# Streamed cross-attention, depthwise convolution and a mixture of ten experts

A Trainium2 kernel in raw Bass, and a series of changes to it. Each change is traced through the code, then its result is given.

The kernel runs attention of 256 tokens over 25088 keys in 28 groups of 896, then a 21-tap depthwise convolution, then ten experts, five of them on gathered rows. Most operands are split into fp16 high and low parts, the scalar engine usually writing the high part and the vector or GpSimd engine the low part, and the tensor engine usually sums three products of them. In a group the scores occupy PSUM banks 0 to 3, the transposed probabilities banks 4 and 5, and the value products banks 6 and 7. The vector engine keeps the running maximum, denominator and accumulator, and the sync engine loads context and weights. Every order between engines comes from explicit semaphore counts, such as `s_pe` for finished tensor-engine stages and `s_ev` for vector-engine results.

## The inputs

The reference program's inputs, by name, type and shape:

~~~text
x: float32 [1, 256, 512]
ctx_1024: float32 [1, 25088, 512]
L0_xattn_Wk: float32 [512, 512]
L0_xattn_Wv: float32 [512, 512]
L0_xattn_bv: float32 [512]
L0_xattn_Wq: float32 [512, 512]
L0_xattn_bq: float32 [512]
L0_xattn_Wo: float32 [512, 512]
L0_xattn_bo: float32 [512]
L0_attn_W1: float32 [512, 512]
L0_attn_W2: float32 [512, 512]
L0_attn_bias: float32 [512]
L0_attn_embeddings_table: float32 [21, 512]
L0_ffn_router_w: float32 [8, 512]
L0_ffn_expert_bias: float32 [8]
L0_ffn_w1: float32 [8, 1024, 512]
L0_ffn_w3: float32 [8, 1024, 512]
L0_ffn_w2: float32 [8, 512, 1024]
L0_ffn_sw1: float32 [2, 1024, 512]
L0_ffn_sw3: float32 [2, 1024, 512]
L0_ffn_sw2: float32 [2, 512, 1024]
~~~

## The kernel

This version passes the check below. Parts that the changes do not touch are left out, as marked.

~~~python
from contextlib import ExitStack
import math
import concourse.bass as bass
from concourse import mybir
P = 128
F32 = mybir.dt.float32
F16 = mybir.dt.float16
U32 = mybir.dt.uint32
ALU = mybir.AluOpType
ACT = mybir.ActivationFunctionType
AX = mybir.AxisListType
D = 512
DC = D // P
TOK = 256
TB = TOK // P
KEYS = 25088
KT = 7
GK = KT * P
NG = KEYS // GK
HALF = GK // 2
PAIRS = 4
TAPS = 21
SPLIT_TAP = 10
PE_TAPS = [(3, j) for j in range(1, TAPS)] + [(2, j) for j in range(SPLIT_TAP, TAPS)]
NE = 8
NS = 2
NX = NS + NE
ND = NS + 3
NC = NX - ND
HID = 1024
HB = HID // P
HH = HID // 2
PIECE = 2048
PIECES = 3 * 4096 // PIECE
SC = 1.0 / math.sqrt(D)
LN_P = 12 * math.log(2.0)
WSC = 64.0
EPS = 1e-5
def need(eng, sem, count):
    if not (isinstance(count, int) and count <= 0):
        eng.wait_ge(sem, count)
def perceiver_kernel(nc, x, ctx_nat, ctx_t, wmats, bq, bv, bo, bias, table, router, ebias, wexp, out):
    with ExitStack() as keep:
        def sb(name, shape, dt, stack=keep):
            return stack.enter_context(nc.sbuf_tensor(name, shape, dt))
        def sem(name):
            return keep.enter_context(nc.semaphore(name))
# ... lines 48 to 158 left out
        ps = keep.enter_context(nc.psum_tensor("ps", [P, 8, 512], F32))
        psS = ps[:, 0:4, :]
        psT = ps[:, 4:6, :]
        psO = ps[:, 6:8, :]
        def cols(bank):
            return ps[:, bank:bank + 2, :].rearrange("p a (b t) -> p (a b) t", t=TOK)
        def square(m):
            parts = wts[:, m].rearrange("p c n -> p (c n)").bitcast(F16).rearrange("p (s c n) -> p s c n", s=2, n=D)
            return parts[:, 0], parts[:, 1]
        landing = [wraw[:, k] for k in range(4)] + [wraw4[:], wraw5[:]]
        def w13(t, par, m):
            return t[:, par, 2 * m:2 * m + 2, :].rearrange("p a (c h) -> p (a c) h", h=HID)
        def w2(t, par):
            return t[:, par, 4:6, :].rearrange("p a (c n) -> p (a c) n", n=D)
# ... lines 173 to 208 left out
        s_hiN = sem("s_hiN")
        s_loN = sem("s_loN")
        s_S = sem("s_S")
        s_cm = sem("s_cm")
        s_mx = sem("s_mx")
        s_ref = sem("s_ref")
        s_alpha = sem("s_alpha")
        s_exp = sem("s_exp")
        s_T = sem("s_T")
        s_pth = sem("s_pth")
        s_ptl = sem("s_ptl")
        s_PV = sem("s_PV")
        s_acc = sem("s_acc")
# ... lines 222 to 260 left out
        PAIR_TILES = [(0, 2), (2, 4), (4, 6), (6, 7)]
        tok_view = lambda a: a.rearrange("o (b p) d -> p (o b) d", p=P)
        H_DONE = 1 + 2 * (TAPS - 1) + SPLIT_TAP
# ... lines 264 to 274 left out
            def load_t(g, slot):
                sp.dma_start(rawT[:, slot], ctx_t[g]).then_inc(s_rawT[slot], 16)
            def load_n(g, slot):
                sp.dma_start(rawN[:, slot], ctx_nat[g]).then_inc(s_rawN[slot], 16)
            def split_t(count):
                sp.wait_ge(s_hiT, 4 * count)
                sp.wait_ge(s_loT, 4 * count)
            def split_n(count):
                sp.wait_ge(s_hiN, 4 * count)
                sp.wait_ge(s_loN, 4 * count)
# ... lines 285 to 297 left out
            def load_square(m):
                if m > 0:
                    sp.wait_ge(s_sql, m)
                sp.dma_start(land[:], wmats[2 + m]).then_inc(s_land, 16)
# ... lines 302 to 318 left out
            def load_piece(expert, k):
                sp.dma_start(landing[k], wexp[expert, :, k * PIECE:(k + 1) * PIECE]).then_inc(s_wraw[k], 16)
# ... lines 321 to 346 left out
        def _(pool):
# ... lines 348 to 351 left out
            nc.gpsimd.iota(iota8[:], pattern=[[1, NE]], base=0, channel_multiplier=0,
                           allow_small_or_imprecise_dtypes=True).then_inc(s_iota, 1)
            nc.gpsimd.memset(comb[:, :, 0:NS], 1.0 / (WSC * WSC)).then_inc(s_iota, 1)
            nc.gpsimd.iota(iota_s[:], pattern=[[1, P]], base=0, channel_multiplier=0,
                           allow_small_or_imprecise_dtypes=True).then_inc(s_iota, 1)
            nc.gpsimd.memset(ones16[:], 1.0).then_inc(s_iota, 1)
            pool.wait_ge(s_iota, 4)
# ... lines 359 to 364 left out
            for b in range(TB):
                nc.gpsimd.tensor_tensor(x1[:, b], x_sb[:, b], bo_b[:], ALU.add).then_inc(s_res, 1)
            for n, (c, j) in enumerate(PE_TAPS):
                if n > 0:
# ... lines 369 to 373 left out
                pool.wait_ge(s_diag, 3 * n + 2)
                nc.gpsimd.tensor_tensor(diagl[:, n], dtap[:], diagh[:, n], ALU.subtract).then_inc(s_diag, 1)
            for h in (1, 0):
                pool.wait_ge(s_xph, 2 - h)
                nc.gpsimd.tensor_tensor(xpl[:, 2 * h:2 * h + 2, TAPS - 1:], xpad[:, 2 * h:2 * h + 2, TAPS - 1:],
                                        xph[:, 2 * h:2 * h + 2, TAPS - 1:], ALU.subtract).then_inc(s_xpl, 1)
            for b in range(TB):
                pool.wait_ge(s_norm, 2 * TB)
                nc.gpsimd.tensor_tensor(x1[:, b], x1[:, b], bias_b[:], ALU.add).then_inc(s_res, 1)
            for n, c in enumerate((0, 1, 3)):
                pool.wait_ge(s_hth, n + 1)
                nc.gpsimd.tensor_tensor(t1l[:, c], t1[:, c], t1h[:, c], ALU.subtract).then_inc(s_htl, 1)
        @block.scalar
        def _(act):
            def root(m):
                act.wait_ge(s_var, m + 1)
                nc.scalar.activation(std[:, m % TB:m % TB + 1], var_e[:, m % TB:m % TB + 1], ACT.Sqrt)\
                    .then_inc(s_std, 1)
            def hi_t(g, par, c):
                nc.scalar.activation(cTh[:, par, c], rawT[:, par, c], ACT.Copy).then_inc(s_hiT, 1)
            def hi_n(par, j):
                a, b = PAIR_TILES[j]
                nc.scalar.activation(cNh[:, par, a:b], rawN[:, par, a:b], ACT.Copy).then_inc(s_hiN, 1)
            def landed(sems, g, par):
                act.wait_ge(sems[par], (g - par) * 8 + 16)
            def softmax(n, par):
                act.wait_ge(s_ref, 2 * n + 2)
                need(act, s_acc, 2 * n - 2)
                nc.scalar.activation(alpha[:, par, :], dm[:, par, :], ACT.Exp, scale=SC).then_inc(s_alpha, 1)
                need(act, s_T, PAIRS * n)
                for b in range(TB):
                    nc.scalar.activation(prob[:, b].rearrange("p (h k) -> p h k", h=2), psS[:, 2 * b:2 * b + 2, 0:HALF],
                                         ACT.Exp, bias=nb[:, par, b:b + 1], scale=SC,
                                         accum_out=rs[:, par, b:b + 1]).then_inc(s_exp, 1)
            def prob_hi(g, j):
                a, b = PAIR_TILES[j]
                act.wait_ge(s_T, PAIRS * g + j + 1)
                nc.scalar.activation(pTh[:, a:b], psT[:, j % 2, 0:(b - a) * TOK].rearrange("p (a t) -> p a t", t=TOK),
                                     ACT.Copy).then_inc(s_pth, 1)
            root(0)
            root(1)
            act.wait_ge(s_pe, 2)
            nc.scalar.activation(xnT[:, 2:4], cols(4)[:, 2:4], ACT.Copy).then_inc(s_eva, 1)
            landed(s_rawT, 0, 0)
            for c in range(DC):
                hi_t(0, 0, c)
            act.wait_ge(s_small, 16 * 7)
            act.wait_ge(s_pe, 4)
            for c in (2, 3):
                last = nc.scalar.activation(qpT[:, c], cols(6)[:, c], ACT.Identity, bias=bq_sb[:, c:c + 1])
            last.then_inc(s_eva, 1)
            for h in range(2):
                act.wait_ge(s_pe, 5 + h)
                nc.scalar.activation(qTh[:, 2 * h:2 * h + 2], cols(4)[:, 2 * h:2 * h + 2], ACT.Copy).then_inc(s_qh, 1)
            landed(s_rawN, 0, 0)
            for j in range(PAIRS):
                hi_n(0, j)
            landed(s_rawT, 1, 1)
            for c in range(DC):
                hi_t(1, 1, c)
            softmax(0, 0)
            def square_hi(m):
                if m < 2:
                    act.wait_ge(s_pe, 6)
                act.wait_ge(s_land, 16 * m + 16)
                nc.scalar.activation(square(m)[0], land[:], ACT.Copy, scale=WSC).then_inc(s_sqh, 1)
            def step(g, par, more_t=True, more=True):
                need(act, s_PV, 2 * g)
                for j in (0, 1):
                    prob_hi(g, j)
                if more_t:
                    landed(s_rawT, g + 2, par)
                    act.wait_ge(s_S, 2 * g + 2)
                    for c in range(DC):
                        hi_t(g + 2, par, c)
                for j in (2, 3):
                    prob_hi(g, j)
                if more:
                    landed(s_rawN, g + 1, 1 - par)
                    for j in (0, 1):
                        hi_n(1 - par, j)
                    softmax(g + 1, 1 - par)
                    for j in (2, 3):
                        hi_n(1 - par, j)
# ... lines 458 to 469 left out
            def split_hi(e, par, k):
                act.wait_ge(s_wraw[k], 16 * e + 16)
                nc.scalar.activation(wh[:, par, k], landing[k], ACT.Copy, scale=WSC).then_inc(s_whi, 1)
            act.wait_ge(s_PV, 2 * NG)
            split_hi(0, 0, 0)
            for h in range(2):
                act.wait_ge(s_pe, 7 + h)
                nc.scalar.activation(t1h[:, 2 * h:2 * h + 2], cols(0)[:, 2 * h:2 * h + 2], ACT.Copy).then_inc(s_eva, 1)
            split_hi(0, 0, 1)
            split_hi(0, 0, 2)
            for c in range(DC):
                act.wait_ge(s_pe, 9 + c // 2)
                nc.scalar.activation(xph[:, c, TAPS - 1:], cols(2)[:, c], ACT.Identity, bias=bv_sb[:, c:c + 1],
                                     scale=1.0 / WSC).then_inc(s_zh, 1)
            split_hi(0, 0, 3)
            root(2)
            root(3)
            act.wait_ge(s_pe, 14)
            nc.scalar.activation(xpad[:, 2:4, TAPS - 1:], cols(0)[:, 2:4], ACT.Copy).then_inc(s_x3, 1)
            act.wait_ge(s_x3, 1)
# ... lines 490 to 508 left out
            def silu(i, slot):
                act.wait_ge(s_H, i + 1)
                need(act, s_h, i - 1)
                nc.scalar.activation(sil[:, slot % 2], ps[:, slot, 0:TOK], ACT.Silu, scale=1.0 / WSC).then_inc(s_sil, 1)
            def hidden_hi(i, slot):
                act.wait_ge(s_h, i + 1)
                need(act, s_h2, i - 3)
                nc.scalar.activation(hh[:, slot], hf[:, slot % 2], ACT.Copy).then_inc(s_hh, 1)
            def gathered_rows(r, bank_h, bank_l):
                act.wait_ge(s_xg, r + 1)
                nc.scalar.activation(xgh[:], ps[:, bank_h, :].rearrange("p (c t) -> p c t", t=P), ACT.Copy)\
                    .then_inc(s_xgh, 1)
                nc.scalar.activation(xgl[:], ps[:, bank_l, :].rearrange("p (c t) -> p c t", t=P), ACT.Copy)\
                    .then_inc(s_xgl, 1)
# ... lines 523 to 542 left out
            def gathered(r):
                e, par = ND + r, (ND + r) % 2
                def half(h):
                    act.wait_ge(s_c1, 2 * r + h + 1)
                    need(act, s_cp, 2 * (r - 1) + h + 1)
                    nc.scalar.activation(csil[:, h], ps[:, 2 * h, :], ACT.Silu, scale=1.0 / WSC).then_inc(s_csil, 1)
                def hidden(h):
                    act.wait_ge(s_cT, 2 * r + h + 1)
                    nc.scalar.activation(chh[:, 4 * h:4 * h + 4], ps[:, 4 + h, :].rearrange("p (c t) -> p c t", t=P),
                                         ACT.Copy).then_inc(s_chh, 1)
                def split(k):
                    if r < NC - 1:
                        split_hi(e + 1, 1 - par, k)
                if r == 0:
                    act.wait_ge(s_h2, HB * ND)
                else:
                    act.wait_ge(s_cY, r)
                split(0)
                split(1)
                half(0)
                split(2)
                split(3)
                hidden(0)
                split(4)
                half(1)
                split(5)
                hidden(1)
                if r < NC - 1:
                    gathered_rows(r + 1, 4, 7)
                act.wait_ge(s_cY, r + 1)
                nc.scalar.activation(yh[:], ps[:, 6, :], ACT.Copy, scale=1.0 / WSC).then_inc(s_yh, 1)
            for r in range(NC):
                gathered(r)
        @block.vector
        def _(dve):
            V = nc.vector
            steps = [0]
            def done(ins):
                steps[0] += 1
                ins.then_inc(s_dve, 1)
                dve.wait_ge(s_dve, steps[0])
            def norm(m, blocks, src, dst):
                for b in blocks:
                    last = V.bn_stats(stats[:, b], src[:, b])
                done(last)
                for b in blocks:
                    last = V.bn_aggr(mv[:, b], stats[:, b])
                done(last)
                for b in blocks:
                    V.tensor_scalar(var_e[:, b:b + 1], mv[:, b, 1:2], EPS, None, ALU.add).then_inc(s_var, 1)
                dve.wait_ge(s_std, m + len(blocks))
                for b in blocks:
                    last = V.reciprocal(rstd[:, b:b + 1], std[:, b:b + 1])
                done(last)
                for b in blocks:
                    V.tensor_scalar(dst[:, b], src[:, b], mv[:, b, 0:1], rstd[:, b:b + 1],
                                    ALU.subtract, ALU.mult).then_inc(s_norm, 1)
            def lo_t(g, par, c):
                dve.wait_ge(s_hiT, 4 * g + c + 1)
                V.tensor_tensor(cTl[:, par, c], rawT[:, par, c], cTh[:, par, c], ALU.subtract).then_inc(s_loT, 1)
            def lo_n(g, par, j):
                a, b = PAIR_TILES[j]
                dve.wait_ge(s_hiN, 4 * g + j + 1)
                V.tensor_tensor(cNl[:, par, a:b], rawN[:, par, a:b], cNh[:, par, a:b], ALU.subtract).then_inc(s_loN, 1)
            def reference_max(n, par):
                for b in range(TB):
                    dve.wait_ge(s_S, 2 * n + b + 1)
                    V.tensor_reduce(cm[:, b:b + 1], psS[:, 2 * b:2 * b + 2, 0:HALF], AX.XY, ALU.max).then_inc(s_cm, 1)
                dve.wait_ge(s_cm, 2 * n + 2)
                V.tensor_tensor(mx[:, par], mx[:, 1 - par], cm[:], ALU.max).then_inc(s_mx, 1)
                dve.wait_ge(s_mx, n + 1)
                V.tensor_scalar(nb[:, par], mx[:, par], -SC, LN_P, ALU.mult, ALU.add).then_inc(s_ref, 1)
                V.tensor_tensor(dm[:, par], mx[:, 1 - par], mx[:, par], ALU.subtract).then_inc(s_ref, 1)
            def prob_lo(g, j):
                a, b = PAIR_TILES[j]
                dve.wait_ge(s_pth, PAIRS * g + j + 1)
                V.tensor_tensor(pTl[:, a:b], psT[:, j % 2, 0:(b - a) * TOK].rearrange("p (a t) -> p a t", t=TOK),
                                pTh[:, a:b], ALU.subtract).then_inc(s_ptl, 1)
            def accumulate(g, par):
                dve.wait_ge(s_exp, 2 * g + 2)
                need(dve, s_den, 2 * g)
                for b in range(TB):
                    V.scalar_tensor_tensor(den[:, b:b + 1], den[:, b:b + 1], alpha[:, par, b:b + 1],
                                           rs[:, par, b:b + 1], ALU.mult, ALU.add).then_inc(s_den, 1)
                need(dve, s_acc, 2 * g)
                for b in range(TB):
                    dve.wait_ge(s_PV, 2 * g + b + 1)
                    V.scalar_tensor_tensor(acc[:, b], acc[:, b], alpha[:, par, b:b + 1], psO[:, b],
                                           ALU.mult, ALU.add).then_inc(s_acc, 1)
            V.memset(mx[:], -1e30).then_inc(s_init, 1)
            V.memset(den[:], 0.0).then_inc(s_init, 1)
            V.memset(acc[:], 0.0).then_inc(s_init, 1)
            dve.wait_ge(s_x, 16)
            norm(0, (0, 1), x_sb, xn)
            dve.wait_ge(s_pe, 1)
            V.tensor_copy(xnT[:, 0:2], cols(4)[:, 0:2]).then_inc(s_ev, 1)
            dve.wait_ge(s_small, 16 * 7)
            dve.wait_ge(s_pe, 3)
            for c in (0, 1):
                last = V.tensor_scalar(qpT[:, c], cols(6)[:, c], bq_sb[:, c:c + 1], None, ALU.add)
            last.then_inc(s_ev, 1)
            for c in range(DC):
                lo_t(0, 0, c)
            for h in range(2):
                dve.wait_ge(s_qh, h + 1)
                V.tensor_tensor(qTl[:, 2 * h:2 * h + 2], cols(4)[:, 2 * h:2 * h + 2], qTh[:, 2 * h:2 * h + 2],
                                ALU.subtract).then_inc(s_ql, 1)
            for j in range(PAIRS):
                lo_n(0, 0, j)
            dve.wait_ge(s_init, 3)
            reference_max(0, 0)
            for c in range(DC):
                lo_t(1, 1, c)
            def step(g, par, more_t=True, more=True):
                for j in (0, 1):
                    prob_lo(g, j)
                if more_t:
                    for c in (0, 1, 2):
                        lo_t(g + 2, par, c)
                for j in (2, 3):
                    prob_lo(g, j)
                if more_t:
                    lo_t(g + 2, par, 3)
                if more:
                    reference_max(g + 1, 1 - par)
                    for j in range(PAIRS):
                        lo_n(g + 1, 1 - par, j)
                accumulate(g, par)
            def square_lo(m):
                dve.wait_ge(s_sqh, m + 1)
                hi, lo = square(m)
                V.scalar_tensor_tensor(lo.rearrange("p c n -> p (c n)"), land[:].rearrange("p c n -> p (c n)"), WSC,
                                       hi.rearrange("p c n -> p (c n)"), ALU.mult, ALU.subtract).then_inc(s_sql, 1)
            step(0, 0)
            square_lo(0)
# ... lines 678 to 686 left out
            step(NG - 1, 1, more_t=False, more=False)
            def split_lo(e, par, k, a=0, b=PIECE):
                n = PIECES * e + k
                dve.wait_ge(s_whi, n + 1)
                last = V.scalar_tensor_tensor(wl[:, par, k, a:b], landing[k][:, a:b], WSC, wh[:, par, k, a:b],
                                              ALU.mult, ALU.subtract)
                if b == PIECE:
                    last.then_inc(s_wlo, 1)
            dve.wait_ge(s_den, 2 * NG)
            done(V.reciprocal(rden[:], den[:]))
            dve.wait_ge(s_acc, 2 * NG)
            for b in range(TB):
                V.tensor_scalar(acc[:, b], acc[:, b], rden[:, b:b + 1], None, ALU.mult).then_inc(s_ev, 1)
            dve.wait_ge(s_PV, 2 * NG)
            V.memset(xpad[:, :, 0:TAPS - 1], 0.0)
            V.memset(xph[:, :, 0:TAPS - 1], 0.0)
            V.memset(xpl[:, :, 0:TAPS - 1], 0.0).then_inc(s_zero, 1)
            for h in range(2):
                dve.wait_ge(s_eva, 3 + h)
                V.tensor_tensor(t1l[:, 2 * h:2 * h + 2], cols(0)[:, 2 * h:2 * h + 2], t1h[:, 2 * h:2 * h + 2],
                                ALU.subtract).then_inc(s_ev, 1)
            for k in range(2):
                split_lo(0, 0, k)
            for c in range(DC):
                dve.wait_ge(s_zh, 2 * (c // 2) + 2)
                V.tensor_scalar(t2[:, c], cols(2)[:, c], 1.0 / WSC, bv_sb[:, c:c + 1], ALU.mult, ALU.add)\
                    .then_inc(s_x3d, 1)
                if c % 2 == 1:
                    dve.wait_ge(s_x3d, c + 1)
                    V.tensor_tensor(xpl[:, c - 1:c + 1, TAPS - 1:], t2[:, c - 1:c + 1], xph[:, c - 1:c + 1, TAPS - 1:],
                                    ALU.subtract).then_inc(s_zl, 1)
            split_lo(0, 0, 2)
            dve.wait_ge(s_res, TB)
            for b in range(TB):
                dve.wait_ge(s_pe, 11 + b)
                last = V.scalar_tensor_tensor(x1[:, b], ps[:, 4 + b, :], 1.0 / WSC, x1[:, b], ALU.mult, ALU.add)
            done(last)
            norm(TB, (0, 1), x1, acc)
            dve.wait_ge(s_pe, 13)
            V.tensor_copy(xpad[:, 0:2, TAPS - 1:], cols(0)[:, 0:2]).then_inc(s_ev, 1)
            dve.wait_ge(s_ev, 7)
            dve.wait_ge(s_x3, 1)
            dve.wait_ge(s_zero, 1)
            order_dve = [(c, j) for j in range(1, TAPS) for c in (0, 1)]
            order_dve += [(2, j) for j in range(1, TAPS) if (2, j) not in PE_TAPS]
            step_of = {}
            for n, (c, j) in enumerate(order_dve):
# ... lines 734 to 741 left out
                step_of[c] = n + 2
            dve.wait_ge(s_pe, 16)
            dve.wait_ge(s_zero, step_of[2])
            V.scalar_tensor_tensor(t1[:, 2], ps[:, 7, 0:TOK], 1.0 / WSC, t1[:, 2], ALU.mult, ALU.add)\
                .then_inc(s_zero, 1)
            dve.wait_ge(s_hth, 4)
            V.tensor_tensor(t1l[:, 2], t1[:, 2], t1h[:, 2], ALU.subtract).then_inc(s_ht2, 1)
            split_lo(0, 0, 3)
            dve.wait_ge(s_res, 2 * TB)
            for b in range(TB):
                dve.wait_ge(s_pe, 17 + b)
                last = V.scalar_tensor_tensor(macc[:, b], ps[:, 2 + b, :], 1.0 / WSC, x1[:, b], ALU.mult, ALU.add)
            done(last)
            norm(2 * TB, (0, 1), macc, acc)
            for h in range(2):
                dve.wait_ge(s_xh, h + 1)
                V.tensor_tensor(xTl[:, 2 * h:2 * h + 2], cols(6)[:, 2 * h:2 * h + 2], xTh[:, 2 * h:2 * h + 2],
                                ALU.subtract).then_inc(s_xl, 1)
            V.tensor_copy(t2[:], cols(6)).then_inc(s_ev, 1)
            split_lo(0, 0, 4)
            split_lo(0, 0, 5)
            def route_top():
                dve.wait_ge(s_pe, 21)
                for b in range(TB):
                    last = V.tensor_tensor(logits[:, b], ps[:, 6, NE * b:NE * b + NE], ebias_b[:], ALU.add)
# ... lines 767 to 769 left out
                done(last)
                V.tensor_tensor(pr[:, :, 0:1], top[:, :, 1:2], top[:, :, 0:1], ALU.subtract).then_inc(s_gap, 1)
                for b in range(TB):
                    last = V.max_index(topi[:, b], top[:, b], logits[:, b])
# ... lines 774 to 804 left out
            def route_mine():
                V.tensor_scalar(mine16[:], comb[:, :, ND:NX], 0.0, None, ALU.is_gt).then_inc(s_mine, 1)
                V.tensor_scalar(mine[:], comb[:, :, ND:NX], 0.0, None, ALU.is_gt).then_inc(s_mine, 1)
                dve.wait_ge(s_mine, 2)
                done(V.tensor_scalar(comb[:, :, ND:NX], comb[:, :, ND:NX], WSC, None, ALU.mult))
# ... lines 810 to 818 left out
            def route_places_t():
                dve.wait_ge(s_placeT, 1)
                V.tensor_copy(placeT[:, 0:4], ps[:, 6, :].bitcast(F16).rearrange("p (r t) -> p r t", t=TOK))\
                    .then_inc(s_placed, 1)
                V.tensor_copy(placeT[:, 4], ps[:, 7, 0:TOK // 2].bitcast(F16)).then_inc(s_placed, 1)
            def rows_lo():
                dve.wait_ge(s_xnh, 1)
                V.tensor_tensor(xnl[:], acc[:], xnh[:], ALU.subtract).then_inc(s_xnl, 1)
            routing = {(0, 1): route_top, (0, 2): route_weights, (0, 3): rows_lo, (0, 5): route_order,
                       (0, 6): route_mine, (1, 4): route_places, (2, 4): route_places_t}
            def product(i, slot):
                dve.wait_ge(s_sil, i + 1)
                need(dve, s_hl, i - 1)
                V.tensor_tensor(hf[:, slot % 2], sil[:, slot % 2], ps[:, slot, TOK:2 * TOK], ALU.mult)\
                    .then_inc(s_h, 1)
            def hidden_lo(i, slot):
                dve.wait_ge(s_hh, i + 1)
                V.tensor_tensor(hl[:, slot], hf[:, slot % 2], hh[:, slot], ALU.subtract).then_inc(s_hl, 1)
# ... lines 837 to 865 left out
            def gathered(r):
                e, par = ND + r, (ND + r) % 2
                def half(h):
                    dve.wait_ge(s_csil, 2 * r + h + 1)
                    need(dve, s_cT, 2 * (r - 1) + h + 1)
                    V.tensor_tensor(ch[:, h], csil[:, h], ps[:, 2 * h + 1, :], ALU.mult).then_inc(s_cp, 1)
                def hidden(h):
                    dve.wait_ge(s_chh, 2 * r + h + 1)
                    V.tensor_tensor(chl[:, 4 * h:4 * h + 4], ps[:, 4 + h, :].rearrange("p (c t) -> p c t", t=P),
                                    chh[:, 4 * h:4 * h + 4], ALU.subtract).then_inc(s_chl, 1)
                def split(k, a=0, b=PIECE):
                    if r < NC - 1:
                        split_lo(e + 1, 1 - par, k, a, b)
                if r == 0:
                    combine(ND - 1)
                split(0)
                split(1)
                half(0)
                if r > 0:
                    combine(e - 1)
                split(2)
                hidden(0)
                split(3)
                half(1)
                split(4, 0, PIECE // 2)
                hidden(1)
                split(4, PIECE // 2)
                split(5)
                dve.wait_ge(s_yh, r + 1)
                V.scalar_tensor_tensor(yl[:], ps[:, 6, :], 1.0 / WSC, yh[:], ALU.mult, ALU.subtract).then_inc(s_yl, 1)
            for r in range(NC):
                gathered(r)
            combine(NX - 1)
        @block.tensor
        def _(pe):
            mm = nc.tensor.matmul
            def transpose_rows(bank, src, sem, count):
                for b in range(TB):
                    pe.wait_ge(sem, count + b + 1)
                    for c in range(DC):
                        last = nc.tensor.transpose(cols(bank)[:, c, b * P:(b + 1) * P], src[:, b, c * P:(c + 1) * P],
                                                   ident[:])
                        if b == TB - 1 and c % 2 == 1:
                            last.then_inc(s_pe, 1)
            def project_t(bank, w, src):
                for o in range(DC):
                    for c in range(DC):
                        last = mm(cols(bank)[:, o], wts[:, w, c, o * P:(o + 1) * P], src[:, c],
                                  start=(c == 0), stop=(c == DC - 1))
                    if o % 2 == 1:
                        last.then_inc(s_pe, 1)
            def scores(n, par, b):
                for c in range(DC):
                    for q, k in ((qTh, cTh), (qTh, cTl), (qTl, cTh)):
                        for h in range(2):
                            last = mm(psS[:, 2 * b + h, 0:HALF], q[:, c, b * P:(b + 1) * P],
                                      k[:, par, c, h * HALF:(h + 1) * HALF],
                                      start=(c == 0 and q is qTh and k is cTh), stop=(c == DC - 1 and q is qTl))
                last.then_inc(s_S, 1)
            def transposes(g, j):
                a, b = PAIR_TILES[j]
# ... lines 927 to 932 left out
            transpose_rows(4, xn, s_norm, 0)
            pe.wait_ge(s_ev, 1)
            pe.wait_ge(s_eva, 1)
            pe.wait_ge(s_wq, 16)
            project_t(6, 0, xnT)
            pe.wait_ge(s_ev, 2)
            pe.wait_ge(s_eva, 2)
            pe.wait_ge(s_wk, 16)
            project_t(4, 1, qpT)
            pe.wait_ge(s_qh, 2)
            pe.wait_ge(s_ql, 2)
            pe.wait_ge(s_hiT, 4)
            pe.wait_ge(s_loT, 4)
            for b in range(TB):
                scores(0, 0, b)
            def step(g, par, more=True):
                pe.wait_ge(s_exp, 2 * g + 2)
                need(pe, s_ptl, PAIRS * g)
                for j in (0, 1):
                    transposes(g, j)
                if more:
                    pe.wait_ge(s_hiT, 4 * g + 8)
                    pe.wait_ge(s_loT, 4 * g + 8)
                    scores(g + 1, 1 - par, 0)
                for j in (2, 3):
                    pe.wait_ge(s_ptl, PAIRS * g + j - 1)
                    transposes(g, j)
                if more:
                    scores(g + 1, 1 - par, 1)
                pe.wait_ge(s_hiN, 4 * g + 4)
                pe.wait_ge(s_loN, 4 * g + 4)
                need(pe, s_acc, 2 * g)
                for b in range(TB):
                    for t in range(KT):
                        if b == 0 and t % 2 == 0:
                            pe.wait_ge(s_pth, PAIRS * g + t // 2 + 1)
                            pe.wait_ge(s_ptl, PAIRS * g + t // 2 + 1)
                        for p, k in ((pTh, cNh), (pTh, cNl), (pTl, cNh)):
                            last = mm(psO[:, b, :], p[:, t, b * P:(b + 1) * P], k[:, par, t],
                                      start=(t == 0 and p is pTh and k is cNh), stop=(t == KT - 1 and p is pTl))
                    last.then_inc(s_PV, 1)
# ... lines 974 to 979 left out
            step(NG - 1, 1, more=False)
            transpose_rows(0, acc, s_ev, 2)
            def parts(out, lhs, rhs, first, final):
                mm(out, lhs[0], rhs[0], start=first, stop=False)
                mm(out, lhs[0], rhs[1], start=False, stop=False)
                return mm(out, lhs[1], rhs[0], start=False, stop=final)
            pe.wait_ge(s_sql, 4)
            sq = [square(m) for m in range(4)]
            for o in range(DC):
                for w, x16 in ((0, t1h), (1, t1h), (0, t1l)):
                    for c in range(DC):
                        if o == 0 and w == 0 and c % 2 == 0:
                            if x16 is t1h:
                                pe.wait_ge(s_eva, 3 + c // 2)
                            else:
                                pe.wait_ge(s_ev, 5 + c // 2)
                        last = mm(cols(2)[:, o], sq[0][w][:, c, o * P:(o + 1) * P], x16[:, c],
                                  start=(c == 0 and w == 0 and x16 is t1h), stop=(c == DC - 1 and x16 is t1l))
                if o % 2 == 1:
                    last.then_inc(s_pe, 1)
            def rows(pair, c, b, pad=0):
                return [t[:, c, pad + b * P:pad + (b + 1) * P] for t in pair]
            def of(m, c):
                return [w[:, c] for w in sq[m]]
            def hi_rows(bank, b, pair, m, c, pad, first):
                for p in range(2):
                    mm(ps[:, bank, :], rows(pair, c, b, pad)[0], of(m, c)[p], start=(first and p == 0), stop=False)
            def lo_rows(bank, b, pair, m, c, pad, final):
                return mm(ps[:, bank, :], rows(pair, c, b, pad)[1], of(m, c)[0], start=False, stop=final)
            for c in range(DC):
                pe.wait_ge(s_zh, c + 1)
                hi_rows(4, 0, (xph, xpl), 1, c, TAPS - 1, c == 0)
            for c in range(2):
                hi_rows(5, 1, (xph, xpl), 1, c, TAPS - 1, c == 0)
            for c in range(DC):
                pe.wait_ge(s_zl, c // 2 + 1)
                last = lo_rows(4, 0, (xph, xpl), 1, c, TAPS - 1, c == DC - 1)
            last.then_inc(s_pe, 1)
            for c in range(2, DC):
                hi_rows(5, 1, (xph, xpl), 1, c, TAPS - 1, False)
            for c in range(DC):
                last = lo_rows(5, 1, (xph, xpl), 1, c, TAPS - 1, c == DC - 1)
            last.then_inc(s_pe, 1)
            transpose_rows(0, acc, s_norm, TB)
            for n, cs in enumerate(((2, 3), (0, 1))):
                pe.wait_ge(s_xph, n + 1)
                for b in range(TB):
                    for c in cs:
                        for p in range(2):
# ... lines 1029 to 1036 left out
            for n, (c, j) in enumerate(PE_TAPS):
# ... lines 1038 to 1041 left out
                if final:
                    last.then_inc(s_pe, 1)
            for n, c in enumerate((0, 1, 3)):
                pe.wait_ge(s_hth, n + 1)
                pe.wait_ge(s_htl, n + 1)
                for b in range(TB):
                    parts(ps[:, 2 + b, :], rows((t1h, t1l), c, b), of(3, c), False, False)
            pe.wait_ge(s_hth, 4)
            for b in range(TB):
                hi_rows(2 + b, b, (t1h, t1l), 3, 2, 0, False)
            pe.wait_ge(s_ht2, 1)
            for b in range(TB):
                lo_rows(2 + b, b, (t1h, t1l), 3, 2, 0, True).then_inc(s_pe, 1)
            transpose_rows(6, acc, s_norm, 2 * TB)
            def router_logits():
                pe.wait_ge(s_ev, 8)
                for b in range(TB):
                    for c in range(DC):
                        last = mm(ps[:, 6, NE * b:NE * b + NE], t2[:, c, b * P:(b + 1) * P], router_sb[:, c],
                                  start=(c == 0), stop=(c == DC - 1))
                last.then_inc(s_pe, 1)
            def first(e, par, b):
                i = HB * e + b
                if b == 0:
                    pe.wait_ge(s_whi, PIECES * e + 4)
                    pe.wait_ge(s_wlo, PIECES * e + 4)
                need(pe, s_h, i - 3)
                for m in range(2):
                    for w, xt in ((wh, xTh), (wl, xTh), (wh, xTl)):
                        for c in range(DC):
                            if i == 0 and m == 0 and w is wh and c % 2 == 0:
                                pe.wait_ge(s_xh if xt is xTh else s_xl, c // 2 + 1)
                            last = mm(ps[:, b % 4, m * TOK:(m + 1) * TOK], w13(w, par, m)[:, c, b * P:(b + 1) * P],
                                      xt[:, c], start=(c == 0 and w is wh and xt is xTh),
                                      stop=(c == DC - 1 and xt is xTl))
                last.then_inc(s_H, 1)
            def second(e, par, b):
                i = HB * e + b
                if b == 0:
                    pe.wait_ge(s_whi, PIECES * e + PIECES)
                    pe.wait_ge(s_wlo, PIECES * e + PIECES)
                    need(pe, s_macc, TB * e)
                pe.wait_ge(s_hh, i + 1)
                pe.wait_ge(s_hl, i + 1)
                for q in range(TB):
                    for h, w in ((hh, wh), (hh, wl), (hl, wh)):
                        last = mm(ps[:, 4 + q, :], h[:, b % 4, q * P:(q + 1) * P], w2(w, par)[:, b],
                                  start=(b == 0 and h is hh and w is wh), stop=(b == HB - 1 and h is hl))
                    if b == HB - 1 and q == 0:
                        last.then_inc(s_Y, 1)
                last.then_inc(s_h2, 1)
# ... lines 1093 to 1098 left out
            def number_rows():
                pe.wait_ge(s_mine, 1)
                mm(ps[:, 6, 0:NC], before16[:], mine16[:, 0], start=True, stop=True)
                mm(ps[:, 6, NC:2 * NC], ones16[:], mine16[:, 0], start=True, stop=False)
                mm(ps[:, 6, NC:2 * NC], before16[:], mine16[:, 1], start=False, stop=True).then_inc(s_slot, 1)
            def turn_places():
                pe.wait_ge(s_place, 1)
# ... lines 1106 to 1118 left out
            def first_gather():
                pe.wait_ge(s_xnl, 1)
                pe.wait_ge(s_placed, 2)
                gather(0, 6, 7)
# ... lines 1123 to 1128 left out
                        first(e + 1, 1 - par, b - HB)
                    if (e, b) in routing:
                        routing[e, b]()
                    second(e, par, b - 2)
            def scatter(r):
                pe.wait_ge(s_yh, r + 1)
                pe.wait_ge(s_yl, r + 1)
                for b in range(TB):
                    mm(ps[:, 7 - b, :], placeT[:, r, b * P:(b + 1) * P], yh[:], start=True, stop=False)
                    mm(ps[:, 7 - b, :], placeT[:, r, b * P:(b + 1) * P], yl[:], start=False, stop=True)\
                        .then_inc(s_cs, 1)
            def gathered(r):
                e, par = ND + r, (ND + r) % 2
                def matrix(m, h):
                    for w, xt in ((wh, xgh), (wl, xgh), (wh, xgl)):
                        if xt is xgl:
                            pe.wait_ge(s_xgl, r + 1)
                        for c in range(DC):
                            last = mm(ps[:, 2 * h + m, :], xt[:, c], w13(w, par, m)[:, c, h * HH:(h + 1) * HH],
                                      start=(c == 0 and w is wh and xt is xgh), stop=(c == DC - 1 and xt is xgl))
                    return last
                def turn(h):
                    pe.wait_ge(s_cp, 2 * r + h + 1)
                    for c in range(4):
                        last = nc.tensor.transpose(ps[:, 4 + h, c * P:(c + 1) * P], ch[:, h, c * P:(c + 1) * P],
                                                   ident[:])
                    last.then_inc(s_cT, 1)
                def output(h):
                    pe.wait_ge(s_chh, 2 * r + h + 1)
                    for hd, w in ((chh, wh), (chh, wl), (chl, wh)):
                        if hd is chl:
                            pe.wait_ge(s_chl, 2 * r + h + 1)
                        for b in range(4 * h, 4 * h + 4):
                            last = mm(ps[:, 6, :], hd[:, b], w2(w, par)[:, b],
                                      start=(b == 0 and hd is chh and w is wh), stop=(b == HB - 1 and hd is chl))
                    return last
                pe.wait_ge(s_xgh, r + 1)
                pe.wait_ge(s_whi, PIECES * e + 4)
                pe.wait_ge(s_wlo, PIECES * e + 4)
                need(pe, s_cp, 2 * r - 1)
                if r == 0:
                    pe.wait_ge(s_h, HB * ND)
                matrix(0, 0)
                matrix(1, 0).then_inc(s_c1, 1)
                if r > 0:
                    scatter(r - 1)
                    pe.wait_ge(s_cp, 2 * r)
                matrix(0, 1)
                if r == 0:
                    pe.wait_ge(s_macc, TB * ND)
                turn(0)
                matrix(1, 1).then_inc(s_c1, 1)
                pe.wait_ge(s_whi, PIECES * e + PIECES)
                pe.wait_ge(s_wlo, PIECES * e + PIECES)
                pe.wait_ge(s_macc, TB * e)
                output(0)
                turn(1)
                if r < NC - 1:
                    gather(r + 1, 4, 7)
                output(1).then_inc(s_cY, 1)
# ... lines 1189 to 1196 left out
def kernel(**inputs):
# ... lines 1198 to 1201 left out
    def chunks(w):
        return w.reshape(DC, P, -1).transpose(1, 0, 2)
    def piece(w):
        return w.reshape(-1, P, w.shape[1]).transpose(1, 0, 2).reshape(P, -1)
# ... lines 1206 to 1226 left out
    for name, v in arrays.items():
        ins[f"{name}_dram"] = np.ascontiguousarray(v)
        args.append(nc.dram_tensor(f"{name}_dram", v.shape, mybir.dt.from_np(v.dtype), kind="ExternalInput").ap())
    args.append(nc.dram_tensor("out_dram", a["x"].shape, F32, kind="ExternalOutput").ap())
# ... lines 1231 to 1234 left out
~~~

## The check

Each version is built for the chip and then run in the instruction-level simulator with its race detector on. The run must end, and the outputs must be finite and agree with the reference within bounds. A version can fail by a data race (a PSUM bank conflict among them), a semaphore race, a deadlock, NaN or inf, wrong values, a read of memory that it has not written, or a refusal by the build. The simulator fills memory that was never written with NaN and refuses most reads of bytes that still belong to an earlier tile.

## Change 1, to the kernel above

~~~diff
--- before.py
+++ after.py
@@ -716,12 +716,12 @@
                     V.tensor_tensor(xpl[:, c - 1:c + 1, TAPS - 1:], t2[:, c - 1:c + 1], xph[:, c - 1:c + 1, TAPS - 1:],
                                     ALU.subtract).then_inc(s_zl, 1)
             split_lo(0, 0, 2)
+            split_lo(0, 0, 3)
             dve.wait_ge(s_res, TB)
             for b in range(TB):
                 dve.wait_ge(s_pe, 11 + b)
-                last = V.scalar_tensor_tensor(x1[:, b], ps[:, 4 + b, :], 1.0 / WSC, x1[:, b], ALU.mult, ALU.add)
-            done(last)
-            norm(TB, (0, 1), x1, acc)
+                done(V.scalar_tensor_tensor(x1[:, b], ps[:, 4 + b, :], 1.0 / WSC, x1[:, b], ALU.mult, ALU.add))
+                norm(TB + b, (b,), x1, acc)
             dve.wait_ge(s_pe, 13)
             V.tensor_copy(xpad[:, 0:2, TAPS - 1:], cols(0)[:, 0:2]).then_inc(s_ev, 1)
             dve.wait_ge(s_ev, 7)
@@ -746,7 +746,6 @@
                 .then_inc(s_zero, 1)
             dve.wait_ge(s_hth, 4)
             V.tensor_tensor(t1l[:, 2], t1[:, 2], t1h[:, 2], ALU.subtract).then_inc(s_ht2, 1)
-            split_lo(0, 0, 3)
             dve.wait_ge(s_res, 2 * TB)
             for b in range(TB):
                 dve.wait_ge(s_pe, 17 + b)
@@ -983,18 +982,13 @@
                 mm(out, lhs[0], rhs[0], start=first, stop=False)
                 mm(out, lhs[0], rhs[1], start=False, stop=False)
                 return mm(out, lhs[1], rhs[0], start=False, stop=final)
+            pe.wait_ge(s_ev, 6)
             pe.wait_ge(s_sql, 4)
             sq = [square(m) for m in range(4)]
             for o in range(DC):
-                for w, x16 in ((0, t1h), (1, t1h), (0, t1l)):
-                    for c in range(DC):
-                        if o == 0 and w == 0 and c % 2 == 0:
-                            if x16 is t1h:
-                                pe.wait_ge(s_eva, 3 + c // 2)
-                            else:
-                                pe.wait_ge(s_ev, 5 + c // 2)
-                        last = mm(cols(2)[:, o], sq[0][w][:, c, o * P:(o + 1) * P], x16[:, c],
-                                  start=(c == 0 and w == 0 and x16 is t1h), stop=(c == DC - 1 and x16 is t1l))
+                for c in range(DC):
+                    last = parts(cols(2)[:, o], [w[:, c, o * P:(o + 1) * P] for w in sq[0]], (t1h[:, c], t1l[:, c]),
+                                 c == 0, c == DC - 1)
                 if o % 2 == 1:
                     last.then_inc(s_pe, 1)
             def rows(pair, c, b, pad=0):
~~~

The change moves `split_lo(0, 0, 3)` earlier, normalises `x1` one block at a time, and runs the `sq[0]` product through `parts` behind one wait on `s_ev`. Two things are to be checked: whether `s_ev` at 6 implies that every chunk of `t1h` and `t1l` is written, and whether the `s_var` and `s_std` counts of each `norm(TB + b, (b,), x1, acc)` match `root(2)` and `root(3)`.

`s_ev` is raised only on the vector engine: by the `xnT` copy, by the last `qpT` operation, by two scalings of `acc` and by two `t1l` halves, which makes six. The seventh raise stands behind `dve.wait_ge(s_pe, 13)`, and the tensor engine raises that count only after this product. Half `h` of `t1l` is issued behind `dve.wait_ge(s_eva, 3 + h)`, and counts 3 and 4 of `s_eva` belong to the two `t1h` halves. So 6 implies that all four chunks of both operands are written. `parts` then forms high by high, high by low and low by high, starting at `c == 0` and stopping at `c == DC - 1`.

The first `norm` leaves `s_var` and `s_std` at 2. `norm(2, (0,), x1, acc)` raises `s_var` to 3 and waits for `s_std` 3, which `root(2)` supplies through column 2 % 2 = 0. `norm(3, (1,), x1, acc)` and `root(3)` meet at 4 through column 1. The moved `split_lo(0, 0, 3)` needs `s_whi` 4 from `split_hi(0, 0, 3)`, which stands ahead of `root(2)` and behind the `xph` work that `s_pe` 9 and 10 release, so no circle closes.

Verdict: it passes the check.

Result: the version passed the check.

## Change 2, on top of change 1

~~~diff
--- before.py
+++ after.py
@@ -982,7 +982,6 @@
                 mm(out, lhs[0], rhs[0], start=first, stop=False)
                 mm(out, lhs[0], rhs[1], start=False, stop=False)
                 return mm(out, lhs[1], rhs[0], start=False, stop=final)
-            pe.wait_ge(s_ev, 6)
             pe.wait_ge(s_sql, 4)
             sq = [square(m) for m in range(4)]
             for o in range(DC):
~~~

The change deletes `pe.wait_ge(s_ev, 6)`, which stood ahead of the `sq[0]` product on the tensor engine. Two things are to be checked: whether a remaining wait orders the product's reads of `t1h` and `t1l` after the writes of both, and whether the banks of `cols(2)` have been released by their last `psS` readers when the product starts writing them.

`transpose_rows(0, acc, s_ev, 2)` waits for `s_ev` 3 and 4, the two scalings of `acc`, and raises `s_pe` 7 and 8. The scalar engine writes the halves of `t1h` only behind `act.wait_ge(s_pe, 7 + h)`, so each half's write begins after the transposes that it reads. The next tensor-engine wait is `pe.wait_ge(s_sql, 4)`. `s_sql` is raised by `square_lo`, whose only wait is on `s_sqh`, and no such call stands between `step(NG - 1, 1, more_t=False, more=False)` and the `t1l` subtractions. It counts weight halves and says nothing about `t1h` or `t1l`.

The first `mm` of `parts` reads `t1h[:, 0]` at once, while the activation that first writes it has only just been released by `s_pe` 7. `t1l` is equally uncovered, but the second `mm` reads it, so `t1h` is met first.

`cols(2)` is banks 2 and 3. Their last `psS` readers are the final maximum and exponentials, and `step(NG - 1, 1, more=False)` waits for `s_exp` 56 = 2 * NG, so the banks are free. The product consumes `t1h` bytes that nothing has yet written for it.

Verdict: it reads memory that it has not written, or goes out of bounds.

Result: the version read memory that it had not written, or went out of bounds.

~~~text
RuntimeError: Attempt to read data for sbuf tensor t1h (id: 92) accessed memory that's potentially conflicting with
  - cNl (line 45, 
~~~

## Change 3, to the kernel above

~~~diff
--- before.py
+++ after.py
@@ -415,13 +415,15 @@
             act.wait_ge(s_pe, 2)
             nc.scalar.activation(xnT[:, 2:4], cols(4)[:, 2:4], ACT.Copy).then_inc(s_eva, 1)
             landed(s_rawT, 0, 0)
-            for c in range(DC):
+            for c in (0, 1):
                 hi_t(0, 0, c)
             act.wait_ge(s_small, 16 * 7)
             act.wait_ge(s_pe, 4)
             for c in (2, 3):
                 last = nc.scalar.activation(qpT[:, c], cols(6)[:, c], ACT.Identity, bias=bq_sb[:, c:c + 1])
             last.then_inc(s_eva, 1)
+            for c in (2, 3):
+                hi_t(0, 0, c)
             for h in range(2):
                 act.wait_ge(s_pe, 5 + h)
                 nc.scalar.activation(qTh[:, 2 * h:2 * h + 2], cols(4)[:, 2 * h:2 * h + 2], ACT.Copy).then_inc(s_qh, 1)
@@ -618,17 +620,23 @@
                 dve.wait_ge(s_pth, PAIRS * g + j + 1)
                 V.tensor_tensor(pTl[:, a:b], psT[:, j % 2, 0:(b - a) * TOK].rearrange("p (a t) -> p a t", t=TOK),
                                 pTh[:, a:b], ALU.subtract).then_inc(s_ptl, 1)
-            def accumulate(g, par):
+            def accumulate(g, par, final=False):
                 dve.wait_ge(s_exp, 2 * g + 2)
                 need(dve, s_den, 2 * g)
                 for b in range(TB):
                     V.scalar_tensor_tensor(den[:, b:b + 1], den[:, b:b + 1], alpha[:, par, b:b + 1],
                                            rs[:, par, b:b + 1], ALU.mult, ALU.add).then_inc(s_den, 1)
+                if final:
+                    dve.wait_ge(s_den, 2 * NG)
+                    done(V.reciprocal(rden[:], den[:]))
                 need(dve, s_acc, 2 * g)
                 for b in range(TB):
                     dve.wait_ge(s_PV, 2 * g + b + 1)
                     V.scalar_tensor_tensor(acc[:, b], acc[:, b], alpha[:, par, b:b + 1], psO[:, b],
                                            ALU.mult, ALU.add).then_inc(s_acc, 1)
+                    if final:
+                        dve.wait_ge(s_acc, 2 * g + b + 1)
+                        V.tensor_scalar(acc[:, b], acc[:, b], rden[:, b:b + 1], None, ALU.mult).then_inc(s_ev, 1)
             V.memset(mx[:], -1e30).then_inc(s_init, 1)
             V.memset(den[:], 0.0).then_inc(s_init, 1)
             V.memset(acc[:], 0.0).then_inc(s_init, 1)
@@ -667,7 +675,7 @@
                     reference_max(g + 1, 1 - par)
                     for j in range(PAIRS):
                         lo_n(g + 1, 1 - par, j)
-                accumulate(g, par)
+                accumulate(g, par, final=not more)
             def square_lo(m):
                 dve.wait_ge(s_sqh, m + 1)
                 hi, lo = square(m)
@@ -692,11 +700,6 @@
                                               ALU.mult, ALU.subtract)
                 if b == PIECE:
                     last.then_inc(s_wlo, 1)
-            dve.wait_ge(s_den, 2 * NG)
-            done(V.reciprocal(rden[:], den[:]))
-            dve.wait_ge(s_acc, 2 * NG)
-            for b in range(TB):
-                V.tensor_scalar(acc[:, b], acc[:, b], rden[:, b:b + 1], None, ALU.mult).then_inc(s_ev, 1)
             dve.wait_ge(s_PV, 2 * NG)
             V.memset(xpad[:, :, 0:TAPS - 1], 0.0)
             V.memset(xph[:, :, 0:TAPS - 1], 0.0)
@@ -914,9 +917,11 @@
                                   start=(c == 0), stop=(c == DC - 1))
                     if o % 2 == 1:
                         last.then_inc(s_pe, 1)
-            def scores(n, par, b):
-                for c in range(DC):
-                    for q, k in ((qTh, cTh), (qTh, cTl), (qTl, cTh)):
+            def scores(n, par, b, first=False):
+                for q, k in ((qTh, cTh), (qTh, cTl), (qTl, cTh)):
+                    for c in range(DC):
+                        if first and k is cTh and c % 2 == 0:
+                            pe.wait_ge(s_qh if q is qTh else s_ql, c // 2 + 1)
                         for h in range(2):
                             last = mm(psS[:, 2 * b + h, 0:HALF], q[:, c, b * P:(b + 1) * P],
                                       k[:, par, c, h * HALF:(h + 1) * HALF],
@@ -939,12 +944,10 @@
             pe.wait_ge(s_eva, 2)
             pe.wait_ge(s_wk, 16)
             project_t(4, 1, qpT)
-            pe.wait_ge(s_qh, 2)
-            pe.wait_ge(s_ql, 2)
             pe.wait_ge(s_hiT, 4)
             pe.wait_ge(s_loT, 4)
             for b in range(TB):
-                scores(0, 0, b)
+                scores(0, 0, b, first=(b == 0))
             def step(g, par, more=True):
                 pe.wait_ge(s_exp, 2 * g + 2)
                 need(pe, s_ptl, PAIRS * g)
@@ -1132,9 +1135,10 @@
                     second(e, par, b - 2)
             def scatter(r):
                 pe.wait_ge(s_yh, r + 1)
-                pe.wait_ge(s_yl, r + 1)
                 for b in range(TB):
                     mm(ps[:, 7 - b, :], placeT[:, r, b * P:(b + 1) * P], yh[:], start=True, stop=False)
+                    if b == 0:
+                        pe.wait_ge(s_yl, r + 1)
                     mm(ps[:, 7 - b, :], placeT[:, r, b * P:(b + 1) * P], yl[:], start=False, stop=True)\
                         .then_inc(s_cs, 1)
             def gathered(r):
~~~

The change delays two `hi_t` calls, folds the final scaling of `acc` into `accumulate`, reorders `scores` with waits inside its first call, and moves the `s_yl` wait inside `scatter`. Two things are to be checked: whether `scatter` writes bank 6 only after `yl` has been computed from it, and whether each chunk of `qTh` and `qTl` is written before `scores` first reads it.

In `scatter`, `ps[:, 7 - b, :]` is bank 7 for `b == 0` and bank 6 for `b == 1`. `yh` and `yl` are both computed from bank 6, by the scalar and the vector engine. Before the wait on `s_yl` stands only the bank 7 matmul of `yh`, and inside `gathered` the `xgl` read of bank 7 has already been awaited in `matrix(0, 0)`. The first write of bank 6 belongs to `b == 1`, behind both `s_yh` and `s_yl` at `r + 1`, so both reads of the bank are complete.

`qTh` and `qTl` are written in halves of two chunks, raising `s_qh` and `s_ql` to 1 and 2. With `first` set, the pair `(qTh, cTh)` waits for `s_qh` 1 at `c == 0` and 2 at `c == 2`. `(qTh, cTl)` follows in program order, and `(qTl, cTh)` waits for `s_ql` 1 and 2 alike. The second block comes after all of these. The delayed `hi_t` calls stay ahead of `qTh` and wait for nothing from the scores.

In the final `accumulate`, `rden` follows `s_den` 56, and each scaling follows its own `s_acc` count, giving `s_ev` 3 and 4.

Verdict: it passes the check.

Result: the version passed the check.

## Change 4, on top of change 3

~~~diff
--- before.py
+++ after.py
@@ -212,6 +212,7 @@
         s_cm = sem("s_cm")
         s_mx = sem("s_mx")
         s_ref = sem("s_ref")
+        s_ref0 = sem("s_ref0")
         s_alpha = sem("s_alpha")
         s_exp = sem("s_exp")
         s_T = sem("s_T")
@@ -396,15 +397,17 @@
                 nc.scalar.activation(cNh[:, par, a:b], rawN[:, par, a:b], ACT.Copy).then_inc(s_hiN, 1)
             def landed(sems, g, par):
                 act.wait_ge(sems[par], (g - par) * 8 + 16)
+            def exponentials(par, b):
+                nc.scalar.activation(prob[:, b].rearrange("p (h k) -> p h k", h=2), psS[:, 2 * b:2 * b + 2, 0:HALF],
+                                     ACT.Exp, bias=nb[:, par, b:b + 1], scale=SC,
+                                     accum_out=rs[:, par, b:b + 1]).then_inc(s_exp, 1)
             def softmax(n, par):
                 act.wait_ge(s_ref, 2 * n + 2)
                 need(act, s_acc, 2 * n - 2)
                 nc.scalar.activation(alpha[:, par, :], dm[:, par, :], ACT.Exp, scale=SC).then_inc(s_alpha, 1)
                 need(act, s_T, PAIRS * n)
                 for b in range(TB):
-                    nc.scalar.activation(prob[:, b].rearrange("p (h k) -> p h k", h=2), psS[:, 2 * b:2 * b + 2, 0:HALF],
-                                         ACT.Exp, bias=nb[:, par, b:b + 1], scale=SC,
-                                         accum_out=rs[:, par, b:b + 1]).then_inc(s_exp, 1)
+                    exponentials(par, b)
             def prob_hi(g, j):
                 a, b = PAIR_TILES[j]
                 act.wait_ge(s_T, PAIRS * g + j + 1)
@@ -433,7 +436,11 @@
             landed(s_rawT, 1, 1)
             for c in range(DC):
                 hi_t(1, 1, c)
-            softmax(0, 0)
+            for b in range(TB):
+                act.wait_ge(s_ref0, b + 1)
+                exponentials(0, b)
+            act.wait_ge(s_ref, 2)
+            nc.scalar.activation(alpha[:, 0, :], dm[:, 0, :], ACT.Exp, scale=SC).then_inc(s_alpha, 1)
             def square_hi(m):
                 if m < 2:
                     act.wait_ge(s_pe, 6)
@@ -612,7 +619,7 @@
                     V.tensor_reduce(cm[:, b:b + 1], psS[:, 2 * b:2 * b + 2, 0:HALF], AX.XY, ALU.max).then_inc(s_cm, 1)
                 dve.wait_ge(s_cm, 2 * n + 2)
                 V.tensor_tensor(mx[:, par], mx[:, 1 - par], cm[:], ALU.max).then_inc(s_mx, 1)
-                dve.wait_ge(s_mx, n + 1)
+                dve.wait_ge(s_mx, n)
                 V.tensor_scalar(nb[:, par], mx[:, par], -SC, LN_P, ALU.mult, ALU.add).then_inc(s_ref, 1)
                 V.tensor_tensor(dm[:, par], mx[:, 1 - par], mx[:, par], ALU.subtract).then_inc(s_ref, 1)
             def prob_lo(g, j):
@@ -622,6 +629,7 @@
                                 pTh[:, a:b], ALU.subtract).then_inc(s_ptl, 1)
             def accumulate(g, par, final=False):
                 dve.wait_ge(s_exp, 2 * g + 2)
+                dve.wait_ge(s_alpha, g + 1)
                 need(dve, s_den, 2 * g)
                 for b in range(TB):
                     V.scalar_tensor_tensor(den[:, b:b + 1], den[:, b:b + 1], alpha[:, par, b:b + 1],
@@ -658,7 +666,13 @@
             for j in range(PAIRS):
                 lo_n(0, 0, j)
             dve.wait_ge(s_init, 3)
-            reference_max(0, 0)
+            for b in range(TB):
+                dve.wait_ge(s_S, b + 1)
+                V.tensor_reduce(cm[:, b:b + 1], psS[:, 2 * b:2 * b + 2, 0:HALF], AX.XY, ALU.max).then_inc(s_cm, 1)
+                dve.wait_ge(s_cm, b + 1)
+                done(V.tensor_tensor(mx[:, 0, b:b + 1], mx[:, 1, b:b + 1], cm[:, b:b + 1], ALU.max))
+                V.tensor_scalar(nb[:, 0, b:b + 1], mx[:, 0, b:b + 1], -SC, LN_P, ALU.mult, ALU.add).then_inc(s_ref0, 1)
+            V.tensor_tensor(dm[:, 0], mx[:, 1], mx[:, 0], ALU.subtract).then_inc(s_ref, 2)
             for c in range(DC):
                 lo_t(1, 1, c)
             def step(g, par, more_t=True, more=True):
@@ -947,7 +961,7 @@
             pe.wait_ge(s_hiT, 4)
             pe.wait_ge(s_loT, 4)
             for b in range(TB):
-                scores(0, 0, b, first=(b == 0))
+                scores(0, 0, b)
             def step(g, par, more=True):
                 pe.wait_ge(s_exp, 2 * g + 2)
                 need(pe, s_ptl, PAIRS * g)
@@ -986,18 +1000,13 @@
                 mm(out, lhs[0], rhs[0], start=first, stop=False)
                 mm(out, lhs[0], rhs[1], start=False, stop=False)
                 return mm(out, lhs[1], rhs[0], start=False, stop=final)
+            pe.wait_ge(s_ev, 6)
             pe.wait_ge(s_sql, 4)
             sq = [square(m) for m in range(4)]
             for o in range(DC):
-                for w, x16 in ((0, t1h), (1, t1h), (0, t1l)):
-                    for c in range(DC):
-                        if o == 0 and w == 0 and c % 2 == 0:
-                            if x16 is t1h:
-                                pe.wait_ge(s_eva, 3 + c // 2)
-                            else:
-                                pe.wait_ge(s_ev, 5 + c // 2)
-                        last = mm(cols(2)[:, o], sq[0][w][:, c, o * P:(o + 1) * P], x16[:, c],
-                                  start=(c == 0 and w == 0 and x16 is t1h), stop=(c == DC - 1 and x16 is t1l))
+                for c in range(DC):
+                    last = parts(cols(2)[:, o], [w[:, c, o * P:(o + 1) * P] for w in sq[0]], (t1h[:, c], t1l[:, c]),
+                                 c == 0, c == DC - 1)
                 if o % 2 == 1:
                     last.then_inc(s_pe, 1)
             def rows(pair, c, b, pad=0):
~~~

The change handles the first group's maxima and exponentials per block through `s_ref0`, calls the first `scores` without `first`, and runs the `sq[0]` product through `parts`. Two things are to be checked: whether the later counts on `s_mx`, `s_ref` and `s_alpha` match their new increments, and whether a wait orders `scores(0, 0, b)` after the writes of `qTh` and `qTl`.

The first group raises no `s_mx`, so `reference_max(n, par)` brings it to `n`, matching `dve.wait_ge(s_mx, n)`. The first `dm` raises `s_ref` by 2, and each later group adds 2, which gives `2 * n + 2`. `alpha` for the first group follows its exponentials and raises `s_alpha` to 1, and `accumulate` waits for `g + 1`. These counts agree.

`scores(0, 0, b)` leaves `first` false, so its inner `pe.wait_ge` never executes. What remains is `s_hiT` 4 and `s_loT` 4. The scalar queue finishes `hi_t(0, 0, 3)` before the `qTh` activations, and the vector queue places all four `lo_t(0, 0, c)` before `qTl`. Both counts can be full with neither tensor written.

The `qTh` half with chunks 0 and 1 waits for `s_pe` 5, which marks only the first half of `project_t(4, 1, qpT)`. The score matmuls on `qTh[:, 0]` come later on the tensor queue, and nothing orders them against that activation. A read can precede the write. `qTl` is also uncovered, but its pair is third in the loop, so `qTh` is met first.

Verdict: it fails with a data race.

Result: the version failed with a data race.

~~~text
RaceCondition: Single-core race (core 0)
WRITE(qTh) without proper synchronization with prior op READ(qTh) which is PE instruction #42, but this WRITE is only synchronized with PE instructions through #32.
Prior Instruction I-2824 :  PE Matmult out=[dt.float32@ps_set+512:[[4096, 128], [1, 448]]] in=[dt.float16@cTh_set+448:[[7168, 128], [1, 448]], dt.float16@qTh_set:[[1024, 128], [1, 128]]] start_tensor_calc=True stop_tensor_calc=False tile_size=(128, 128) tile_position=(0, 0) 
Current Instruction I-578 : ACT Activation wait:S[s_pe]>=5 out=[dt.float16@qTh_set:[[1024, 128], [1, 512]]] in=[dt.float32@ps_set+2048:[[4096, 128], [1, 512]], 0, 1, 0] func=ActivationFunctionType.Copy  update:S[s_qh]++1
~~~
